# A change to a kernel

A Trainium2 kernel in raw Bass for eight cores. Each change is traced through the code before it is run; then its result is given, and at the end why.

## The inputs

From the reference program:

~~~python
kernel_name = 'mk_recurrent_d1_jaxref_2048_70be0d'
~~~

The reference program's inputs, by name, type and shape, before any split over the cores:

~~~text
L0_attn_x: float32 [4, 4096, 2048]
L0_attn_wq_down: float32 [1536, 2048]
L0_attn_wq_up: float32 [2048, 1536]
L0_attn_wq_rope: float32 [1024, 1536]
L0_attn_q_norm_w: float32 [1536]
L0_attn_wkv_down: float32 [512, 2048]
L0_attn_kv_norm_w: float32 [512]
L0_attn_wkv_up: float32 [4096, 512]
L0_attn_wk_rope: float32 [64, 2048]
L0_attn_wo: float32 [2048, 2048]
L0_ffn_gate_w: float32 [5632, 2048]
L0_ffn_up_w: float32 [5632, 2048]
L0_ffn_down_w: float32 [2048, 5632]
L0_ffn_gate_s: float32 [5632]
L0_ffn_up_s: float32 [5632]
L0_ffn_down_s: float32 [2048]
~~~

## The kernel

This version passes the check below. Parts that the changes do not touch are left out, as marked.

~~~python
import math
import numpy as np
import ml_dtypes
from contextlib import ExitStack
import concourse.bass as bass
import concourse.mybir as mybir
from concourse.bass_utils import run_bass_kernel_spmd
F32 = mybir.dt.float32
BF16 = mybir.dt.bfloat16
AF = mybir.ActivationFunctionType
ALU = mybir.AluOpType
AX = mybir.AxisListType
BF = ml_dtypes.bfloat16
B_, S, D = 4, 4096, 2048
NH, DN, DR, DV = 16, 128, 64, 128
QR, KVR, INTER = 1536, 512, 5632
NDC = D // 128
# ... lines 18 to 23 stand in the diff
THETA = 10000.0
OWN = S // 2
NB = OWN // 128
VS = 132
def _own_rows(par):
    return np.concatenate([np.arange(128) + (2 * i + par) * 128 for i in range(NB)])
# ... lines 30 to 33 left out
def _tiles(mat, rows, cols):
# ... lines 35 to 38 left out
def _prep(inputs):
# ... lines 40 to 68 left out
    for c in range(8):
        b, par = c // 2, c % 2
        own, oth = _own_rows(par), _own_rows(1 - par)
        rows = np.concatenate([own, oth])
# ... lines 73 to 85 left out
class Gate:
    def __init__(self, e):
        self.e = e
        self.passed = {}
    def wait_ge(self, sem, n):
        if n > self.passed.get(sem.name, 0):
            self.e.wait_ge(sem, n)
            self.passed[sem.name] = n
class Tally:
    def __init__(self, sem, step=1):
        self.sem, self.step, self.n = sem, step, 0
    def up(self, ins):
        ins.then_inc(self.sem, self.step)
        self.n += self.step
        return self.n
def rank(keys):
    return {k: i + 1 for i, k in enumerate(keys)}
def r3(ap2d, nchunks):
    return ap2d.rearrange("p (a f) -> p a f", a=nchunks)
LAG = 4
NP, NPT = 4, 6
# ... lines 107 to 112 stand in the diff
    ein = "ExternalInput"
    xk_d = dt("xk", [S, D], F32, ein)
    csk_d = dt("csk", [128, S], F32, ein)
    csq_d = dt("csq", [256, OWN], F32, ein)
    mask_d = dt("mask", [128, 256], BF16, ein)
    wqd_d = dt("wqd", [128, NDC * QR], F32, ein)
# ... lines 119 to 121 left out
    wup_d = dt("wup", [NH * 128, 20 * 128], F32, ein)
    wo_d = dt("woP", [4 * 128, NH * 512], F32, ein)
    gate_d = dt("gateP", [NIC * 128, D], F32, ein)
    up_d = dt("upP", [NIC * 128, D], F32, ein)
    down_d = dt("downP", [4 * 128, NIC * 512], F32, ein)
    qnw_d = dt("qnw", [128, NRQ], F32, ein)
    kvnw_d = dt("kvnw", [128, NRKV], F32, ein)
    gs_d = dt("gs", [128, NIC], F32, ein)
    us_d = dt("us", [128, NIC], F32, ein)
    ds_d = dt("ds", [128, D], F32, ein)
    i16_d = dt("ident16", [128, 128], BF16, ein)
    i32_d = dt("ident32", [128, 128], F32, ein)
    out_d = dt("out", [OWN, D], F32, "ExternalOutput")
    xnscr = dt("xnscr", [4 * 128, NDC * 512], BF16, "Internal")
    kvscr = dt("kvscr", [8 * 128, NRKV * 512], BF16, "Internal")
    qpscr = dt("qpscr", [8 * 128, OWN], BF16, "Internal")
    oscr = dt("oscr", [4 * 128, NH * 512], BF16, "Internal")
# ... lines 139 to 145 stand in the diff
        sems = lambda n, k: [sem(f"{n}{i}") for i in range(k)]
        i16 = sbt("i16", [128, 128], BF16)
        i32 = sbt("i32", [128, 128], F32)
# ... lines 149 to 157 stand in the diff
            sb = lambda n, sh, d: ctx.enter_context(nc.sbuf_tensor(n, sh, d))
            ps = lambda n, sh, d: ctx.enter_context(nc.psum_tensor(n, sh, d))
            wqd = sb("wqd_s", [128, NDC * QR], BF16)
            wkvd = sb("wkvd_s", [128, NDC * KVR], BF16)
            wkr = sb("wkr_s", [128, NDC * 128], BF16)
            qnw = sb("qnw_s", [128, NRQ], F32)
            kvnw = sb("kvnw_s", [128, NRKV], F32)
            xb = [sb(f"xb{i}", [128, D], F32) for i in range(2)]
            xn = [sb(f"xn{i}", [128, D], BF16) for i in range(2)]
            xt = [sb(f"xt{i}", [128, NDC * 512], BF16) for i in range(2)]
            st6 = [sb(f"st6_{i}", [128, 24], F32) for i in range(2)]
            mv = [sb(f"mv{i}", [128, 2], F32) for i in range(2)]
            ln = [sb(f"ln{i}", [128, 6], F32) for i in range(2)]
# ... lines 171 to 183 left out
            consts_in, kvw_in, qw_in = sem("a_consts_in"), sem("a_kvw_in"), sem("a_qw_in")
            x_in, xt_in, cs_in = sems("a_x_in", 2), sems("a_xt_in", 8), sems("a_cs_in", 2)
            xn_out, kv_out = sems("a_xn_out", 2), sem("a_kv_out")
            job_done, sum_done, bc_done = sem("a_job_done"), sem("a_sum_done"), sem("a_bc_done")
            ln_root, xn_done, sq_done = sem("a_ln_root"), sem("a_xn_done"), sem("a_sq_done")
            n_root, rb_done = sem("a_n_root"), sem("a_rb_done")
            add_done = sem("a_add_done")
            ones_set, var_inv, ln_set, freed = sem("a_ones_set"), sem("a_var_inv"), sem("a_ln_set"), sem("a_freed")
            kro_set, n_inv, u_read = sem("a_kro_set"), sem("a_n_inv"), sem("a_u_read")
# ... lines 193 to 491 left out
        sbc = lambda n, sh, d: cctx.enter_context(nc.sbuf_tensor(n, sh, d))
        kk, vv, qn, qp = [None] * 2, [None] * 2, [None] * 2, [None] * 2
        gw, uw = [None] * 2, [None] * 2
# ... lines 495 to 502 left out
        pads_set, hd_in, gu_in = sem("pads_set"), sems("hd_in", 2), sems("gu_in", 2)
        with ExitStack() as ctx:
            sb = lambda n, sh, d: ctx.enter_context(nc.sbuf_tensor(n, sh, d))
# ... lines 506 to 517 left out
            csq_in, wqr_in, qp_out = sem("r_csq_in"), sems("r_wqr_in", 4), sems("r_qp_out", 2)
            kv_in, wup_in, st_out = sems("r_kv_in", 8), sems("r_wup_in", 2), sems("r_st_out", 10)
            rot_mm, rot_set, rot_out = sem("r_rot_mm"), sem("r_rot_set"), sem("r_rot_out")
            piece_mm, act_copy, dve_copy, ones_v = sem("r_piece_mm"), sem("r_act_copy"), sem("r_dve_copy"), sem("r_ones_v")
# ... lines 522 to 527 left out
            def landing(m):
# ... lines 529 to 532 left out
                return r3(stv[k - 6][:], 8)[:, :, 0:128], r3(src[:], 8)
            def load_head(e, h):
                rows = slice(h * 128, (h + 1) * 128)
                i = h % 2
                e.dma_start(out=qn[i][:], in_=qscr[rows, :]).then_inc(hd_in[i], 16)
                for z in range(2):
                    row = ((h // 4) * 2 + z) * 128 + 32 * (h % 4)
                    e.dma_start(out=qp[i][z * 32:(z + 1) * 32, :], in_=qpscr[row:row + 32, :]).then_inc(hd_in[i], 16)
# ... lines 541 to 548 stand in the diff
                e.wait_ge(stage_done, ENGINES)
                for c in range(8):
                    e.dma_start(out=r3(kvcn[:], NRKV)[:, :, c * 512:(c + 1) * 512],
                                in_=r3(kvscr[c * 128:(c + 1) * 128, :], NRKV)).then_inc(kv_in[c], 16)
                for h in range(NH):
                    for k, (kind, c) in enumerate(PIECES):
                        copied(g, h * NPC + k)
                        rows = slice(h * 128, (h + 1) * 128)
                        if kind == "q":
                            dst, src = qscr[rows, c * 512:(c + 2) * 512], stg[k]
                        elif kind == "k":
                            dst, src = kscr[rows, c * 512:(c + 2) * 512], stg[k]
                        else:
                            dst, src = vscr[rows, c * 4 * VS:(c + 2) * 4 * VS], stv[k - 6]
                        e.dma_start(out=dst, in_=src[:]).then_inc(st_out[k], 16)
                        if k == 5:
                            for z in range(2):
                                row = ((h // 4) * 2 + z) * 128
# ... lines 567 to 569 left out
                for k in range(NPC):
                    g.wait_ge(st_out[k], 16 * NH)
                for z in range(2):
                    g.wait_ge(qp_out[z], 16 * NH)
# ... lines 574 to 608 left out
            def r_tensor(e):
                g = Gate(e)
                e.wait_ge(stage_done, ENGINES)
                for h in range(NH):
# ... lines 613 to 623 left out
                    for k, (kind, cc) in enumerate(PIECES):
                        m = h * NPC + k
                        copied(g, m - 3)
                        for z in range(2):
# ... lines 628 to 631 left out
                            if kind == "q":
                                for r in range(NRQ):
                                    mm = e.matmul(bk, W[:, (8 + r) * 128:(9 + r) * 128],
                                                  qraw[:, r * OWN + c * 512:r * OWN + (c + 1) * 512],
                                                  start=(r == 0), stop=(r == NRQ - 1))
                            elif kind == "k":
                                for r in range(NRKV):
                                    mm = e.matmul(bk, W[:, r * 128:(r + 1) * 128],
                                                  kvcn[:, r * S + c * 512:r * S + (c + 1) * 512],
                                                  start=(r == 0), stop=(r == NRKV - 1))
                            else:
                                for u in range(4):
                                    for r in range(NRKV):
                                        k0 = r * S + (c * 4 + u) * 128
                                        mm = e.matmul(bk[:, u * 128:(u + 1) * 128], kvcn[:, k0:k0 + 128],
# ... lines 647 to 653 left out
            def r_vec(e):
# ... lines 655 to 660 left out
                for h in range(NH):
# ... lines 662 to 666 left out
                    e.tensor_tensor(rp[0][:], E[:], cc, ALU.mult).then_inc(rot_set, 1)
                    e.tensor_tensor(rp[3][:], E[:], ss, ALU.mult).then_inc(rot_set, 1)
                    g.wait_ge(rot_mm, 2 * h + 2)
                    e.tensor_tensor(rp[1][:], O[:], ss, ALU.mult).then_inc(rot_set, 1)
                    e.tensor_tensor(rp[2][:], O[:], cc, ALU.mult).then_inc(rot_set, 1)
                    for k in range(1, NPC, 2):
                        m = h * NPC + k
                        dst, src = landing(m)
                        g.wait_ge(st_out[k], 16 * h)
                        g.wait_ge(piece_mm, m + 1)
                        e.tensor_copy(dst, src).then_inc(dve_copy, 1)
                g.wait_ge(rot_set, 4 * NH)
                g.wait_ge(dve_copy, NPC * NH // 2)
                e.nop().then_inc(stage_done, 1)
            @blk.scalar
            def r_scalar(e):
# ... lines 683 to 687 left out
                for h in range(NH):
                    for k in range(0, NPC, 2):
                        m = h * NPC + k
                        dst, src = landing(m)
                        g.wait_ge(st_out[k], 16 * h)
                        g.wait_ge(piece_mm, m + 1)
                        e.activation(dst, src, AF.Copy).then_inc(act_copy, 1)
                g.wait_ge(act_copy, NPC * NH // 2)
                g.wait_ge(csq_in, 32)
# ... lines 697 to 709 stand in the diff
            ps = lambda n, sh, d: ctx.enter_context(nc.psum_tensor(n, sh, d))
            pp = [sbc(f"pp{i}", [128, 1024], BF16) for i in range(NP)]
            pt = [sbc(f"pt{i}", [128, 1024], BF16) for i in range(NPT)]
            ost = [sbc(f"ost{i}", [128, OWN], BF16) for i in range(2)]
            ot = [sbc(f"ot{i}", [128, OWN], BF16) for i in range(2)]
            oacc = [sbc(f"oacc{i}", [128, VS], F32) for i in range(4)]
            nmx = [sbc(f"nmx{i}", [128, 1], F32) for i in range(8)]
            bia = [sbc(f"bia{i}", [128, 1], F32) for i in range(8)]
            fac = [sbc(f"fac{i}", [128, 1], F32) for i in range(8)]
            linv = [sbc(f"linv{i}", [128, 1], F32) for i in range(4)]
# ... lines 720 to 726 stand in the diff
            gu = sbc("gu", [128, NIC], F32)
            ps_s = [ps(f"ps_s{i}", [128, 1024], F32) for i in range(2)]
            ps_o = [ps(f"ps_o{i}", [128, 512], F32) for i in range(2)]
# ... lines 730 to 736 stand in the diff
            gu_mm, th_set, tg_set, h_set, gc_set = sem("b_gu_mm"), sem("b_th_set"), sem("b_tg_set"), sem("b_h_set"), sem("b_gc_set")
            UNITS = []
            for h in range(NH):
                for oi, i in enumerate(BORDER):
                    ns = i // 4 + 1
# ... lines 742 to 744 left out
            PER_H = NU // NH
            LASTU = {h: (h + 1) * PER_H - 1 for h in range(NH)}
            NGU = NIC * 4
            def width(i, s_, ns):
                return 512 if s_ < ns - 1 else 128 * (i % 4 + 1)
            def product_time(n):
                _, i, s_, ns, _ = UNITS[n]
# ... lines 752 to 790 left out
            def b_sync(e):
                g = Gate(e)
                e.wait_ge(stage_done, 2 * ENGINES)
                for ev_ in EVC:
                    if ev_[0] == "S":
                        n = ev_[1]
                        h, i, s_, ns, _ = UNITS[n]
# ... lines 798 to 802 left out
                    elif ev_[0] == "store" and ev_[1] < NH - 1 or ev_ == ("ot", NH - 1):
                        h = ev_[1]
                        g.wait_ge(o_set, (h + 1) * NB)
                        g.wait_ge(o_out[h % 2], 16 * (h // 2))
                        e.dma_start_transpose(out=r3(ot[h % 2][:], NB), in_=ost[h % 2][:]).then_inc(ot_in[h % 2], 16)
                for i in range(2):
                    g.wait_ge(ot_in[i], 16 * (NH // 2))
                e.nop().then_inc(stage_done, 1)
            @blk.gpsimd
            def b_gp(e):
                g = Gate(e)
                e.wait_ge(stage_done, 2 * ENGINES)
                load_gu(e, 1)
                e.memset(qp[1][64:128, :], 0.0).then_inc(pads_set, 1)
                g.wait_ge(pads_set, 2)
                def store_o(h):
# ... lines 819 to 824 stand in the diff
                        h, i = row // NB, BORDER[row % NB]
                        if row % NB == 0:
                            g.wait_ge(ot_in[h % 2], 16 * (h // 2))
                        g.wait_ge(inv_set, row + 1)
                        g.wait_ge(o_set, row)
                        e.tensor_scalar(ost[h % 2][:, i * 128:(i + 1) * 128], oacc[row % 4][:, 0:128],
                                        linv[row % 4][:], None, ALU.mult, ALU.bypass).then_inc(o_set, 1)
                    elif ev_[0] == "load":
                        h = ev_[1]
                        if h >= 2:
                            g.wait_ge(pv_done, LASTU[h - 2] + 1)
                        load_head(e, h)
                    elif ev_[0] == "store" and ev_[1] >= 1:
                        store_o(ev_[1] - 1)
                    elif ev_[0] == "U":
# ... lines 840 to 860 stand in the diff
                g = Gate(e)
                e.wait_ge(stage_done, 2 * ENGINES)
                for ev_ in EVC:
                    if ev_[0] == "S":
                        n = ev_[1]
                        h, i, s_, ns, _ = UNITS[n]
# ... lines 867 to 872 left out
                        P = r3(ps_s[n % 2][:], 2)
                        diag = s_ == ns - 1
                        qs = slice(i * 128, (i + 1) * 128)
                        ks = [slice(z * OWN + s_ * 512, z * OWN + s_ * 512 + w) for z in range(2)]
# ... lines 877 to 879 left out
                        for z in range(2):
                            mm = e.matmul(P[:, z, 0:w], qp[h % 2][:, qs], kro[:, ks[z]],
                                          start=False, stop=not diag, skip_group_check=True)
                        if diag:
                            for z in range(2):
                                mm = e.matmul(P[:, z, w - 128:w], i16[:], mask[:, z * 128:(z + 1) * 128],
                                              start=False, stop=True, skip_group_check=True)
                        mm.then_inc(sc_done, 1)
                    elif ev_[0] == "PV":
                        n = ev_[1]
                        h, i, s_, ns, _ = UNITS[n]
# ... lines 891 to 895 left out
                        for j in range(2 * nt):
                            kt = (j // nt) * NB + s_ * 4 + j % nt
                            mm = e.matmul(ps_o[n % 2][:, 0:129], pt[n % NPT][:, j * 128:(j + 1) * 128],
                                          V[:, kt, 0:129], start=(j == 0), stop=(j == 2 * nt - 1))
                        mm.then_inc(pv_done, 1)
                    elif ev_[0] in ("G", "U"):
                        u = ev_[1]
                        i, hf = u // 4, u % 4
                        if ev_[0] == "G":
# ... lines 905 to 907 left out
                            bk, W = ps_g, gw[i % 2]
                        else:
                            g.wait_ge(h_set, u)
                            bk, W = ps_u, uw[i % 2]
                        for dc in range(NDC):
                            mm = e.matmul(bk[:], W[:, dc * 128:(dc + 1) * 128], xc[hf][:, dc * 512:(dc + 1) * 512],
# ... lines 914 to 919 left out
            def b_vec(e):
# ... lines 921 to 923 left out
                e.tensor_scalar(gh[:], gs[:], 0.5, None, ALU.mult, ALU.bypass).then_inc(gc_set, 1)
                g.wait_ge(gc_set, 1)
                e.tensor_tensor(gu[:], gh[:], us[:], ALU.mult).then_inc(gc_set, 1)
                g.wait_ge(gc_set, 2)
                for ev_ in EVC:
                    if ev_[0] == "S":
                        n = ev_[1]
                        h, i, s_, ns, _ = UNITS[n]
# ... lines 932 to 934 left out
                        e.tensor_reduce(nmx[n % 8][:], r3(ps_s[n % 2][:], 2)[:, :, 0:w], AX.XY, ALU.max,
                                        negate=True)._wait_ge(sc_done, n + 1).then_inc(max_set, 1)
# ... lines 937 to 942 left out
                        b._wait_ge(max_set, n + 1).then_inc(bia_set, 1)
                    elif ev_[0] == "merge":
                        n = ev_[1]
                        h, i, s_, ns, row = UNITS[n]
                        A = oacc[row % 4]
                        O = ps_o[n % 2]
                        if s_ == 0:
                            g.wait_ge(o_set, row - 3)
                            e.tensor_copy(A[:, 0:129], O[:, 0:129])._wait_ge(pv_done, n + 1).then_inc(merged, 1)
                        else:
                            g.wait_ge(act_done, FAC[n])
                            g.wait_ge(merged, n)
                            e.scalar_tensor_tensor(A[:, 0:129], A[:, 0:129], fac[n % 8][:], O[:, 0:129],
                                                   ALU.mult, ALU.add)._wait_ge(pv_done, n + 1).then_inc(merged, 1)
                        if s_ == ns - 1:
# ... lines 958 to 971 stand in the diff
                g.wait_ge(h_set, NGU)
                e.nop().then_inc(stage_done, 1)
            @blk.scalar
            def b_scalar(e):
                g = Gate(e)
                e.wait_ge(stage_done, 2 * ENGINES)
                for out_, in_ in ((gs, gs_d), (us, us_d)):
                    e.dma_start(out=out_[:], in_=in_).then_inc(gs_in, 16)
# ... lines 980 to 982 left out
                for ev_ in EVC:
                    if ev_[0] == "S":
                        n = ev_[1]
                        h, i, s_, ns, _ = UNITS[n]
# ... lines 987 to 989 left out
                        e.activation(r3(pp[n % NP][:, 0:2 * w], 2), r3(ps_s[n % 2][:], 2)[:, :, 0:w], AF.Exp,
                                     bias=bia[n % 8][:], scale=scq[:, i:i + 1])._wait_ge(
                                         bia_set, n + 1).then_inc(act_done, 1)
                        if s_ > 0:
                            g.wait_ge(merged, n - 7)
                            e.activation(fac[n % 8][:], bia[(n - 1) % 8][:], AF.Exp, bias=bia[n % 8][:],
                                         scale=-1.0).then_inc(act_done, 1)
# ... lines 997 to 1003 stand in the diff
                for c in range(4):
# ... lines 1005 to 1140 stand in the diff
    maps, metas = _prep(inputs)
    if "nc" not in _BUILD_CACHE:
        _BUILD_CACHE["nc"] = build()
    nc = _BUILD_CACHE["nc"]
    res = run_bass_kernel_spmd(nc, maps, core_ids=list(range(8)))
    y = np.empty((B_, S, D), dtype=np.float32)
# ... lines 1147 to 1149 left out
~~~

## The check

Each version is built for the chip and then run in the instruction-level simulator with its race detector on. The run must end, and the outputs must be finite and agree with the reference within bounds. A version can fail by a data race, a semaphore race, a deadlock, NaN or inf, wrong values, a read of memory that it has not written, or a refusal by the build. The simulator fills memory that was never written with NaN and refuses most reads of bytes that still belong to an earlier tile.

## Change 1, to the kernel above

~~~diff
--- before.py
+++ after.py
@@ -18,6 +18,7 @@
 NRQ = QR // 128
 NRKV = KVR // 128
 NIC = INTER // 128
+NHC = NIC // 2
 SCALE = 1.0 / math.sqrt(DN + DR)
 EPS_LN, EPS_RMS = 1e-5, 1e-6
 NEG = -1.0e30
@@ -107,6 +108,8 @@
 BORDER = [15, 0, 14, 1, 13, 2, 12, 3, 11, 4, 10, 5, 9, 6, 8, 7]
 CSEQ = [0, 4, 1, 5, 2, 6, 3, 7]
 ENGINES = 5
+IORD = [i + z * NHC for i in range(NHC) for z in range(2)]
+A11, A12, A22, S1, S2, S3, S4 = range(7)
 def build():
     nc = bass.Bass("TRN2", target_bir_lowering=False)
     dt = lambda name, shape, dtype, kind: nc.dram_tensor(name, shape, dtype, kind=kind).ap()
@@ -139,7 +142,7 @@
     qscr = dt("qscr", [NH * 128, OWN], BF16, "Internal")
     kscr = dt("kscr", [NH * 128, S], BF16, "Internal")
     vscr = dt("vscr", [NH * 128, 32 * VS], BF16, "Internal")
-    hscr = dt("hscr", [2 * 128, NIC * 1024], BF16, "Internal")
+    hscr = dt("hscr", [7 * 128, NHC * 1024], BF16, "Internal")
     with ExitStack() as gctx:
         sbt = lambda n, sh, d: gctx.enter_context(nc.sbuf_tensor(n, sh, d))
         sem = lambda n: gctx.enter_context(nc.semaphore(n))
@@ -149,9 +152,10 @@
         ones = sbt("ones", [128, 128], F32)
         mask = sbt("mask_s", [128, 256], BF16)
         scq = sbt("scq", [128, NB], F32)
-        kro = sbt("kro", [128, S], BF16)
         stage_done = sem("stage_done")
         blk = gctx.enter_context(nc.Block())
+        kctx = gctx.enter_context(ExitStack())
+        kro = kctx.enter_context(nc.sbuf_tensor("kro", [128, S], BF16))
         rctx = gctx.enter_context(ExitStack())
         qraw = rctx.enter_context(nc.sbuf_tensor("qraw", [128, NRQ * OWN], BF16, side="right"))
         with ExitStack() as ctx:
@@ -541,8 +545,9 @@
                 e.dma_start(out=kk[i][:], in_=kscr[rows, :]).then_inc(hd_in[i], 16)
                 e.dma_start(out=vv[i][:], in_=vscr[rows, :]).then_inc(hd_in[i], 16)
             def load_gu(e, i):
-                e.dma_start(out=gw[i % 2][:], in_=gate_d[i * 128:(i + 1) * 128, :]).then_inc(gu_in[i % 2], 16)
-                e.dma_start(out=uw[i % 2][:], in_=up_d[i * 128:(i + 1) * 128, :]).then_inc(gu_in[i % 2], 16)
+                r0 = IORD[i] * 128
+                e.dma_start(out=gw[i % 2][:], in_=gate_d[r0:r0 + 128, :]).then_inc(gu_in[i % 2], 16)
+                e.dma_start(out=uw[i % 2][:], in_=up_d[r0:r0 + 128, :]).then_inc(gu_in[i % 2], 16)
             @blk.sync
             def r_sync(e):
                 g = Gate(e)
@@ -697,13 +702,15 @@
                 e.nop().then_inc(stage_done, 1)
         rctx.close()
         dctx = gctx.enter_context(ExitStack())
-        dw = [dctx.enter_context(nc.sbuf_tensor(f"dw{i}", [128, 4 * 512], BF16, side="right")) for i in range(4)]
-        dw_in = sems("d_dw_in", 4)
-        def load_dw(e, q):
-            blk_, pc = q // 11, q % 11
-            db = blk_ % 4
-            e.dma_start(out=dw[q % 4][:], in_=down_d[db * 128:(db + 1) * 128, pc * 2048:(pc + 1) * 2048]).then_inc(
-                dw_in[q % 4], 16)
+        PIECE = [(0, 4), (4, 10), (10, 16), (16, 22)]
+        NPI = len(PIECE)
+        PIECE_OF = {ic: k for k, (a, b) in enumerate(PIECE) for ic in range(a, b)}
+        b11 = [dctx.enter_context(nc.sbuf_tensor(f"b11_{k}", [128, (PIECE[k][1] - PIECE[k][0]) * 512], BF16, side="right"))
+               for k in range(2)]
+        b11_in = sems("d_b11_in", NPI)
+        def load_piece(e, tile, sem_, db, half, k):
+            a, b = (half * NHC + ic for ic in PIECE[k])
+            e.dma_start(out=tile[k][:], in_=down_d[db * 128:(db + 1) * 128, a * 512:b * 512]).then_inc(sem_, 16)
         with ExitStack() as ctx:
             head_tiles(1)
             sb = lambda n, sh, d: ctx.enter_context(nc.sbuf_tensor(n, sh, d))
@@ -720,7 +727,8 @@
             xc = [sbc(f"xc{i}", [128, NDC * 512], BF16) for i in range(4)]
             th = [sbc(f"th{i}", [128, 512], F32) for i in range(2)]
             tg = sbc("tg", [128, 512], F32)
-            hst = [sbc(f"hst{i}", [128, 1024], BF16) for i in range(3)]
+            hst = [sbc(f"hst{i}", [128, 1024], BF16) for i in range(4)]
+            hs2, hs3 = sbc("hs2", [128, 1024], BF16), sbc("hs3", [128, 1024], BF16)
             gs = sbc("gs_s", [128, NIC], F32)
             us = sbc("us_s", [128, NIC], F32)
             gh = sbc("gh", [128, NIC], F32)
@@ -730,7 +738,7 @@
             ps_g = ps("ps_g", [128, 512], F32)
             ps_u = ps("ps_u", [128, 512], F32)
             p_in, xc_in, gs_in = sems("b_p_in", NPT), sems("b_xc_in", 4), sem("b_gs_in")
-            ot_in, o_out, h_out = sems("b_ot_in", 2), sems("b_o_out", 2), sems("b_h_out", 3)
+            ot_in, o_out, h_out, hs_set = sems("b_ot_in", 2), sems("b_o_out", 2), sems("b_h_out", 7), sem("b_hs_set")
             sc_done, pv_done, act_done = sem("b_sc_done"), sem("b_pv_done"), sem("b_act_done")
             max_set, bia_set, merged, inv_set = sem("b_max_set"), sem("b_bia_set"), sem("b_merged"), sem("b_inv_set")
             o_set = sem("b_o_set")
@@ -819,6 +827,30 @@
                     g.wait_ge(ot_in[h % 2], 16 * (h // 2 + 1))
                     dst = oscr.rearrange("(g p) (h f) -> p g h f", p=128, h=NH)
                     e.dma_start(out=dst[:, :, h, :], in_=r3(ot[h % 2][:], 4)).then_inc(o_out[h % 2], 16)
+                def put_h(j, quad, tile):
+                    e.dma_start(out=hscr[j * 128:(j + 1) * 128, quad * 1024:(quad + 1) * 1024],
+                                in_=tile[:]).then_inc(h_out[j], 16)
+                def store_h(quad, k):
+                    if k != 1:
+                        put_h((A11, None, A12, A22)[k], quad, hst[k])
+                def store_sums(quad):
+                    n = 4 * quad
+                    a11, a21, a12, a22 = hst
+                    g.wait_ge(h_out[S3], 16 * quad)
+                    e.tensor_tensor(hs3[:], a11[:], a21[:], ALU.subtract).then_inc(hs_set, 1)
+                    g.wait_ge(hs_set, n + 1)
+                    put_h(S3, quad, hs3)
+                    e.tensor_tensor(a21[:], a21[:], a22[:], ALU.add).then_inc(hs_set, 1)
+                    g.wait_ge(hs_set, n + 2)
+                    put_h(S1, quad, a21)
+                    g.wait_ge(h_out[S2], 16 * quad)
+                    e.tensor_tensor(hs2[:], a21[:], a11[:], ALU.subtract).then_inc(hs_set, 1)
+                    g.wait_ge(hs_set, n + 3)
+                    put_h(S2, quad, hs2)
+                    g.wait_ge(h_out[A11], 16 * (quad + 1))
+                    e.tensor_tensor(a11[:], a12[:], hs2[:], ALU.subtract).then_inc(hs_set, 1)
+                    g.wait_ge(hs_set, n + 4)
+                    put_h(S4, quad, a11)
                 for ev_ in EVC:
                     if ev_[0] == "norm":
                         row = ev_[1]
@@ -840,21 +872,21 @@
                         u = ev_[1]
                         i, hf = u // 4, u % 4
                         if hf % 2 == 1:
-                            t = u // 2
                             g.wait_ge(h_set, u + 1)
-                            e.dma_start(out=hscr[(hf // 2) * 128:(hf // 2 + 1) * 128, i * 1024:(i + 1) * 1024],
-                                        in_=hst[t % 3][:]).then_inc(h_out[t % 3], 16)
+                            store_h(u // 8, u // 2 % 4)
+                        if hf == 3 and i % 2 == 1:
+                            store_sums(u // 8)
                         if hf == 3 and i + 2 < NIC:
                             load_gu(e, i + 2)
-                        if hf == 3 and i >= NIC - 4:
-                            load_dw(e, i - (NIC - 4))
+                        if hf == 3 and i >= NIC - 2:
+                            load_piece(e, b11, b11_in[i - (NIC - 2)], 0, 0, i - (NIC - 2))
                 if NH % 2 == 0:
                     store_o(NH - 2)
                 store_o(NH - 1)
                 for i in range(2):
                     g.wait_ge(o_out[i], 16 * (NH // 2))
-                for t in range(3):
-                    g.wait_ge(h_out[t], 16 * len(range(t, NGU // 2, 3)))
+                for j in range(7):
+                    g.wait_ge(h_out[j], 16 * NHC)
                 e.nop().then_inc(stage_done, 1)
             @blk.tensor
             def b_tensor(e):
@@ -958,14 +990,15 @@
                             e.reciprocal(linv[row % 4][:], A[:, 128:129])._wait_ge(merged, n + 1).then_inc(inv_set, 1)
                     elif ev_[0] == "U":
                         u = ev_[1]
-                        i, t = u // 4, u // 2
+                        i, quad, k = IORD[u // 4], u // 8, u // 2 % 4
                         g.wait_ge(th_set, u + 1)
                         g.wait_ge(h_set, u)
                         e.scalar_tensor_tensor(tg[:], th[u % 2][:], 1.0, ps_g[:], ALU.add, ALU.mult).then_inc(tg_set, 1)
                         if u % 2 == 0:
-                            g.wait_ge(h_out[t % 3], 16 * (t // 3))
+                            g.wait_ge(h_out[(S4, S1, A12, A22)[k]], 16 * quad)
+                            g.wait_ge(hs_set, 4 * quad)
                         g.wait_ge(tg_set, u + 1)
-                        e.scalar_tensor_tensor(hst[t % 3][:, (u % 2) * 512:(u % 2 + 1) * 512], ps_u[:], gu[:, i:i + 1],
+                        e.scalar_tensor_tensor(hst[k][:, (u % 2) * 512:(u % 2 + 1) * 512], ps_u[:], gu[:, i:i + 1],
                                                tg[:], ALU.mult, ALU.mult)._wait_ge(gu_mm, 2 * u + 2).then_inc(h_set, 1)
                 g.wait_ge(merged, NU)
                 g.wait_ge(inv_set, NH * NB)
@@ -997,7 +1030,7 @@
                     elif ev_[0] == "G":
                         u = ev_[1]
                         g.wait_ge(tg_set, u - 1)
-                        e.activation(th[u % 2][:], ps_g[:], AF.Tanh, scale=gh[:, u // 4:u // 4 + 1])._wait_ge(
+                        e.activation(th[u % 2][:], ps_g[:], AF.Tanh, scale=gh[:, IORD[u // 4]:IORD[u // 4] + 1])._wait_ge(
                             gu_mm, 2 * u + 1).then_inc(th_set, 1)
                 g.wait_ge(act_done, n_act)
                 g.wait_ge(th_set, NGU)
@@ -1005,136 +1038,296 @@
                     g.wait_ge(xc_in[c], 16)
                 e.nop().then_inc(stage_done, 1)
         cctx.close()
+        kctx.close()
         with ExitStack() as ctx:
             sb = lambda n, sh, d: ctx.enter_context(nc.sbuf_tensor(n, sh, d))
             ps = lambda n, sh, d: ctx.enter_context(nc.psum_tensor(n, sh, d))
-            hdn = sb("hdn", [128, NIC * 1024], BF16)
-            oc = [sb(f"oc{i}", [128, NH * 512], BF16) for i in range(2)]
+            piece = lambda n, ks: [sb(f"{n}_{k}", [128, (PIECE[k][1] - PIECE[k][0]) * 512], BF16) for k in ks]
+            b11 = b11 + piece("b11", range(2, NPI))
+            b12, b21, b22 = (piece(n, range(NPI)) for n in ("b12", "b21", "b22"))
+            NA = 10
+            ar = [sb(f"ar{i}", [128, 1024], BF16) for i in range(NA)]
+            oc = [sb(f"oc{i}", [128, NH * 256], BF16) for i in range(2)]
             wo = sb("wo_s", [128, NH * 512], BF16)
             ds = sb("ds_s", [128, D], F32)
-            yt = [sb(f"yt{i}", [128, 512], F32) for i in range(8)]
+            ya, yb, yc = ([sb(f"y{z}{i}", [128, 512], F32) for i in range(8)] for z in "abc")
             xo = [sb(f"xo{i}", [128, 512], F32) for i in range(4)]
             bk = [ps(f"bk{i}", [128, 512], F32) for i in range(8)]
-            ds_in, oc_in, wo_in, hd2_in = sem("d_ds_in"), sems("d_oc_in", 2), sem("d_wo_in"), sems("d_hdn_in", 11)
+            b12_in, b21_in, b22_in = sem("d_b12_in"), sem("d_b21_in"), sem("d_b22_in")
+            ds_in, wo_in, oc_in, ar_in = sem("d_ds_in"), sem("d_wo_in"), sems("d_oc_in", 2), sems("d_ar_in", NA)
             xo_in, out_out = sems("d_xo_in", 4), sems("d_out_out", 8)
-            d_mm, w_mm, dw_used = sem("d_d_mm"), sem("d_w_mm"), sem("d_dw_used")
-            y_set, t_set, r_set, fin = sem("d_y_set"), sem("d_t_set"), sem("d_r_set"), sem("d_fin")
-            def used(g, q):
-                b_, j = q // 11, q % 11
-                if j == 10:
-                    g.wait_ge(d_mm, 8 * b_ + 8)
+            bank_mm, ar_used = sem("d_bank_mm"), sem("d_ar_used")
+            p1_kept, bank_read, b_set = sem("d_p1_kept"), sem("d_bank_read"), sem("d_b_set")
+            y_set, silu_set, fin = sem("d_y_set"), sem("d_silu_set"), sem("d_fin")
+            GROUPS = [(0, 4)] + [(a, a + 2) for a in range(4, 18, 2)] + [(18, 22)]
+            NG = len(GROUPS)
+            LEFT = {"P1": A11, "P2": A12, "P3": S4, "P4": A22, "P5": S1, "P6": S2, "P7": S3}
+            RIGHT = {"P1": b11, "P2": b21, "P3": b22, "P4": b21, "P5": b11, "P6": b11, "P7": b12}
+            RIGHT_SUM = {"P6": "T2", "P7": "T3", "P4": "T4", "P5": "T1"}
+            OPENS = ("P1", "P6", "P5")
+            PASSES = ["P1", "P2", "W11", "P6", "P7", "P4", "W21", "P5", "P3", "W22", "W12"]
+            STEPS = [(p, name) for p in range(2) for name in PASSES]
+            HOLD = {"W11": yb, "W21": ya, "W22": yc, "W12": yb}
+            BANK = rank([(p, name, tt) for p, name in STEPS for tt in range(8)])
+            READ = rank([(p, name, tt) for p, name in STEPS if name not in ("P1", "P2") for tt in range(8)])
+            USED = rank([(p, name, gi) for p, name in STEPS if name[0] == "P" for gi in range(NG - 1)])
+            BSET = rank([(p, t, c) for p in range(2) for t in ("T3", "T2", "T4", "T1") for c in range(NHC // 2)])
+            YS = rank([(p, w, tt) for p in range(2) for w in ("W11", "W21", "W22", "W12") for tt in range(8)])
+            CHUNK = {k: i for i, k in enumerate((p, name, ic) for p, name in STEPS if name[0] == "P" for ic in range(NHC))}
+            GROUP_OF = {ic: gi for gi, (a, b) in enumerate(GROUPS) for ic in range(a, b)}
+            CHUNKS = list(CHUNK)
+            OC = {k: i for i, k in enumerate((p, name, pr) for p, name in STEPS if name[0] == "W" for pr in range(4))}
+            OCS = list(OC)
+            BEFORE = {k: STEPS[i - 1] for i, k in enumerate(STEPS) if i > 0}
+            def cols(p, w):
+                db = p + (2 if w[2] == "2" else 0)
+                return slice(db * 512, (db + 1) * 512)
+            def rows(w, tt):
+                r0 = (1024 if w[1] == "2" else 0) + tt * 128
+                return slice(r0, r0 + 128)
+            def two(tile, c):
+                k = PIECE_OF[2 * c]
+                a = (2 * c - PIECE[k][0]) * 512
+                return tile[k][:, a:a + 1024]
+            def one(tile, ic):
+                k = PIECE_OF[ic]
+                a = (ic - PIECE[k][0]) * 512
+                return tile[k][:, a:a + 512]
+            def used(g, p, name, gi):
+                if gi < NG - 1:
+                    g.wait_ge(ar_used, USED[p, name, gi])
                 else:
-                    g.wait_ge(dw_used, 10 * b_ + j + 1)
-            def place(k):
-                b_, tt = k // 8, k % 8
-                row = (b_ // 4) * 1024 + tt * 128
-                return slice(row, row + 128), slice((b_ % 4) * 512, (b_ % 4 + 1) * 512)
+                    g.wait_ge(bank_mm, BANK[p, name, 7])
+            def passed(g, p, name):
+                g.wait_ge(bank_mm, BANK[p, name, 7])
             @blk.sync
             def c_sync(e):
                 g = Gate(e)
                 e.wait_ge(stage_done, 3 * ENGINES)
-                for g2 in range(2):
-                    for j in range(11):
-                        if g2 == 1:
-                            used(g, 33 + j)
-                        e.dma_start(out=hdn[:, j * 4096:(j + 1) * 4096],
-                                    in_=hscr[g2 * 128:(g2 + 1) * 128, j * 4096:(j + 1) * 4096]).then_inc(hd2_in[j], 16)
-                    for k in range(0, 24) if g2 == 0 else range(24, 64):
-                        rows, cols = place(k)
-                        g.wait_ge(fin, k + 1)
-                        e.dma_start(out=out_d[rows, cols], in_=yt[k % 8][:]).then_inc(out_out[k % 8], 16)
-                for i in range(8):
-                    e.wait_ge(out_out[i], 16 * 8)
+                for p, name in STEPS:
+                    if name[0] == "P":
+                        j = LEFT[name]
+                        for ic in range(NHC):
+                            n = CHUNK[p, name, ic]
+                            if n >= NA:
+                                pp_, pn, pic = CHUNKS[n - NA]
+                                used(g, pp_, pn, GROUP_OF[pic])
+                            e.dma_start(out=ar[n % NA][:], in_=hscr[j * 128:(j + 1) * 128, ic * 1024:(ic + 1) * 1024]).then_inc(
+                                ar_in[n % NA], 16)
+                    else:
+                        for pr in range(4):
+                            n = OC[p, name, pr]
+                            gq, f = (2 if name[1] == "2" else 0) + pr // 2, (pr % 2) * 256
+                            if n >= 2:
+                                op, ow, opr = OCS[n - 2]
+                                g.wait_ge(bank_mm, BANK[op, ow, 2 * opr + 1])
+                            e.dma_start(out=r3(oc[n % 2][:], NH),
+                                        in_=r3(oscr[gq * 128:(gq + 1) * 128, :], NH)[:, :, f:f + 256]).then_inc(
+                                            oc_in[n % 2], 16)
             @blk.gpsimd
             def c_gp(e):
                 g = Gate(e)
                 e.wait_ge(stage_done, 3 * ENGINES)
-                def load_wo(b_, z):
-                    db = b_ % 4
-                    g.wait_ge(w_mm, 8 * b_)
-                    e.dma_start(out=wo[:, z * 2048:(z + 1) * 2048],
-                                in_=wo_d[db * 128:(db + 1) * 128, z * 2048:(z + 1) * 2048]).then_inc(wo_in, 16)
-                for q in range(4, 88):
-                    used(g, q - 4)
-                    load_dw(e, q)
-                    if (q - 4) % 11 in (1, 3, 5, 6):
-                        load_wo((q - 4) // 11, (1, 3, 5, 6).index((q - 4) % 11))
+                def load_wo(db):
+                    for z in range(4):
+                        e.dma_start(out=wo[:, z * 2048:(z + 1) * 2048],
+                                    in_=wo_d[db * 128:(db + 1) * 128, z * 2048:(z + 1) * 2048]).then_inc(wo_in, 16)
+                for k in range(2, NPI):
+                    load_piece(e, b11, b11_in[k], 0, 0, k)
+                for k in range(NPI):
+                    load_piece(e, b21, b21_in, 0, 1, k)
+                for k in range(NPI):
+                    load_piece(e, b12, b12_in, 2, 0, k)
+                    load_piece(e, b22, b22_in, 2, 1, k)
+                load_wo(0)
+                passed(g, 0, "P7")
+                for k in range(NPI):
+                    load_piece(e, b12, b12_in, 3, 0, k)
+                passed(g, 0, "P4")
+                for k in range(NPI):
+                    load_piece(e, b21, b21_in, 1, 1, k)
+                passed(g, 0, "W21")
+                load_wo(2)
+                passed(g, 0, "P5")
+                for k in range(NPI):
+                    load_piece(e, b11, b11_in[k], 1, 0, k)
+                passed(g, 0, "P3")
+                for k in range(NPI):
+                    load_piece(e, b22, b22_in, 3, 1, k)
+                passed(g, 0, "W12")
+                load_wo(1)
+                passed(g, 1, "W21")
+                load_wo(3)
             @blk.tensor
             def c_tensor(e):
                 g = Gate(e)
                 e.wait_ge(stage_done, 3 * ENGINES)
-                for b_ in range(8):
-                    g2 = b_ // 4
-                    for ic in range(NIC):
-                        q = b_ * 11 + ic // 4
-                        if ic % 4 == 0:
-                            g.wait_ge(dw_in[q % 4], 16 * (q // 4 + 1))
-                            g.wait_ge(hd2_in[ic // 4], 16 * (g2 + 1))
+                def bank_ready(p, name, tt):
+                    if (p, name) in BEFORE:
+                        q, prev = BEFORE[p, name]
+                        if prev == "P1":
+                            g.wait_ge(p1_kept, 8 * q + tt + 1)
+                        elif prev == "P2":
+                            g.wait_ge(y_set, YS[q, "W11", tt])
+                        else:
+                            g.wait_ge(bank_read, READ[q, prev, tt])
+                for p, name in STEPS:
+                    if name[0] == "P":
+                        for gi, (a, b) in enumerate(GROUPS):
+                            for ic in range(a, b):
+                                n = CHUNK[p, name, ic]
+                                g.wait_ge(ar_in[n % NA], 16 * (n // NA + 1))
+                                if name == "P1":
+                                    g.wait_ge(b11_in[PIECE_OF[ic]], 16 * (p + 1))
+                                elif name == "P2":
+                                    g.wait_ge(b21_in, 16 * NPI * (p + 1))
+                                elif name == "P3":
+                                    g.wait_ge(b22_in, 16 * NPI * (p + 1))
+                                else:
+                                    g.wait_ge(b_set, BSET[p, RIGHT_SUM[name], ic // 2])
+                            for tt in range(8):
+                                if a == 0:
+                                    bank_ready(p, name, tt)
+                                for ic in range(a, b):
+                                    n = CHUNK[p, name, ic]
+                                    mm = e.matmul(bk[tt][:], ar[n % NA][:, tt * 128:(tt + 1) * 128], one(RIGHT[name], ic),
+                                                  start=(name in OPENS and ic == 0), stop=(ic == NHC - 1),
+                                                  skip_group_check=True)
+                                if b == NHC:
+                                    mm.then_inc(bank_mm, 1)
+                            if b < NHC:
+                                mm.then_inc(ar_used, 1)
+                    else:
+                        g.wait_ge(wo_in, 64 * (2 * p + (2 if name[2] == "2" else 1)))
                         for tt in range(8):
-                            if ic == 0:
-                                g.wait_ge(r_set, 8 * (b_ - 1) + tt + 1)
-                            mm = e.matmul(bk[tt][:], hdn[:, ic * 1024 + tt * 128:ic * 1024 + (tt + 1) * 128],
-                                          dw[q % 4][:, (ic % 4) * 512:(ic % 4 + 1) * 512],
-                                          start=(ic == 0), stop=(ic == NIC - 1))
-                            if ic == NIC - 1:
-                                mm.then_inc(d_mm, 1)
-                        if ic % 4 == 3 and ic < NIC - 1:
-                            mm.then_inc(dw_used, 1)
-                    g.wait_ge(wo_in, 64 * (b_ + 1))
-                    for tt in range(8):
-                        g.wait_ge(oc_in[tt // 4], 16 * (g2 + 1))
-                        g.wait_ge(y_set, 8 * b_ + tt + 1)
-                        for hh in range(NH):
-                            mm = e.matmul(bk[tt][:], oc[tt // 4][:, hh * 512 + (tt % 4) * 128:hh * 512 + (tt % 4 + 1) * 128],
-                                          wo[:, hh * 512:(hh + 1) * 512], start=(hh == 0), stop=(hh == NH - 1))
-                        mm.then_inc(w_mm, 1)
+                            n = OC[p, name, tt // 2]
+                            g.wait_ge(oc_in[n % 2], 16 * (n // 2 + 1))
+                            bank_ready(p, name, tt)
+                            for hh in range(NH):
+                                f = hh * 256 + (tt % 2) * 128
+                                mm = e.matmul(bk[tt][:], oc[n % 2][:, f:f + 128], wo[:, hh * 512:(hh + 1) * 512],
+                                              start=(hh == 0), stop=(hh == NH - 1), skip_group_check=True)
+                            mm.then_inc(bank_mm, 1)
             @blk.vector
             def c_vec(e):
                 g = Gate(e)
                 e.wait_ge(stage_done, 3 * ENGINES)
                 g.wait_ge(ds_in, 16)
-                for b_ in range(8):
-                    k0, db = 8 * b_, b_ % 4
+                def put(p, t, c, dst, in0, in1, op):
+                    g.wait_ge(b_set, BSET[p, t, c] - 1)
+                    e.tensor_tensor(two(dst, c), two(in0, c), two(in1, c), op).then_inc(b_set, 1)
+                def t3(p, c):
+                    g.wait_ge(b12_in, 16 * NPI * (p + 1))
+                    g.wait_ge(b22_in, 16 * NPI * (p + 1))
+                    put(p, "T3", c, b12, b22, b12, ALU.subtract)
+                def t2(p, c):
+                    passed(g, p, "P1")
+                    g.wait_ge(b_set, BSET[p, "T3", c])
+                    put(p, "T2", c, b11, b12, b11, ALU.add)
+                def t4(p, c):
+                    passed(g, p, "P2")
+                    g.wait_ge(b_set, BSET[p, "T2", c])
+                    put(p, "T4", c, b21, b21, b11, ALU.subtract)
+                def t1(p, c):
+                    passed(g, p, "P6")
+                    g.wait_ge(b_set, BSET[p, "T4", c])
+                    put(p, "T1", c, b11, b22, b11, ALU.subtract)
+                def add_kept(p, name, tt, out_, kept):
+                    if name in ("P6", "P7"):
+                        g.wait_ge(out_out[tt], 16 * (4 * p + 1))
+                    if name in ("P5", "P3"):
+                        g.wait_ge(bank_read, READ[p, "P7" if name == "P5" else "P6", tt])
+                    else:
+                        g.wait_ge(p1_kept, 8 * p + tt + 1)
+                    g.wait_ge(bank_mm, BANK[p, name, tt])
+                    e.tensor_tensor(out_[tt][:], bk[tt][:], kept[tt][:], ALU.add).then_inc(bank_read, 1)
+                def scale(p, name, w, tt):
+                    Y = HOLD[w][tt]
+                    g.wait_ge(bank_read, READ[p, name, tt])
+                    e.tensor_tensor(Y[:], Y[:], ds[:, cols(p, w)], ALU.mult).then_inc(y_set, 1)
+                def finish(p, w, tt):
+                    Y = HOLD[w][tt]
+                    k = YS[p, w, tt]
+                    g.wait_ge(silu_set, k)
+                    g.wait_ge(bank_mm, BANK[p, w, tt])
+                    e.tensor_tensor(Y[:], bk[tt][:], Y[:], ALU.mult).then_inc(bank_read, 1)
+                    g.wait_ge(xo_in[(k - 1) % 4], 16 * ((k - 1) // 4 + 1))
+                    g.wait_ge(bank_read, READ[p, w, tt])
+                    e.tensor_tensor(Y[:], Y[:], xo[(k - 1) % 4][:], ALU.add).then_inc(fin, 1)
+                def added(p, name, w):
+                    for tt in range(9):
+                        if tt < 8:
+                            add_kept(p, name, tt, HOLD[w], HOLD[w])
+                        if tt > 0:
+                            scale(p, name, w, tt - 1)
+                C2 = NHC // 2
+                for p in range(2):
+                    for c in range(C2):
+                        t3(p, c)
+                    for c in range(C2):
+                        t2(p, c)
                     for tt in range(8):
-                        g.wait_ge(out_out[tt], 16 * b_)
-                        g.wait_ge(d_mm, k0 + tt + 1)
-                        e.tensor_tensor(yt[tt][:], bk[tt][:], ds[:, db * 512:(db + 1) * 512],
-                                        ALU.mult).then_inc(y_set, 1)
+                        g.wait_ge(out_out[tt], 64 * p)
+                        g.wait_ge(bank_mm, BANK[p, "P2", tt])
+                        e.tensor_tensor(yb[tt][:], bk[tt][:], ds[:, cols(p, "W11")], ALU.mult).then_inc(y_set, 1)
                     for tt in range(8):
-                        k = k0 + tt
-                        g.wait_ge(t_set, k + 1)
-                        g.wait_ge(w_mm, k + 1)
-                        e.tensor_tensor(yt[tt][:], bk[tt][:], yt[tt][:], ALU.mult).then_inc(r_set, 1)
-                        g.wait_ge(xo_in[k % 4], 16 * (k // 4 + 1))
-                        g.wait_ge(r_set, k + 1)
-                        e.tensor_tensor(yt[tt][:], yt[tt][:], xo[k % 4][:], ALU.add).then_inc(fin, 1)
+                        for c in range(2 * tt, min(2 * tt + 2, C2)):
+                            t4(p, c)
+                        finish(p, "W11", tt)
+                    for tt in range(8):
+                        add_kept(p, "P6", tt, yb, ya)
+                    for c in range(C2):
+                        t1(p, c)
+                    for tt in range(8):
+                        add_kept(p, "P7", tt, yc, ya)
+                    added(p, "P4", "W21")
+                    for tt in range(8):
+                        finish(p, "W21", tt)
+                    added(p, "P5", "W22")
+                    added(p, "P3", "W12")
+                    for w in ("W22", "W12"):
+                        for tt in range(8):
+                            finish(p, w, tt)
             @blk.scalar
             def c_scalar(e):
                 g = Gate(e)
                 e.wait_ge(stage_done, 3 * ENGINES)
+                KEYS = list(YS)
                 def load_x(k):
-                    rows, cols = place(k)
-                    g.wait_ge(fin, k - 3)
-                    e.dma_start(out=xo[k % 4][:], in_=xk_d[rows, cols]).then_inc(xo_in[k % 4], 16)
-                def load_oc(gq):
-                    e.dma_start(out=oc[gq % 2][:], in_=oscr[gq * 128:(gq + 1) * 128, :]).then_inc(oc_in[gq % 2], 16)
+                    p, w, tt = KEYS[k]
+                    if k >= 4:
+                        g.wait_ge(fin, k - 3)
+                    e.dma_start(out=xo[k % 4][:], in_=xk_d[rows(w, tt), cols(p, w)]).then_inc(xo_in[k % 4], 16)
+                def silu(p, w):
+                    for tt in range(8):
+                        Y = HOLD[w][tt]
+                        g.wait_ge(y_set, YS[p, w, tt])
+                        e.activation(Y[:], Y[:], AF.Silu).then_inc(silu_set, 1)
+                def store(p, w):
+                    for tt in range(8):
+                        k = YS[p, w, tt]
+                        g.wait_ge(fin, k)
+                        e.dma_start(out=out_d[rows(w, tt), cols(p, w)], in_=HOLD[w][tt][:]).then_inc(out_out[tt], 16)
+                        if k + 3 < 64:
+                            load_x(k + 3)
                 e.dma_start(out=ds[:], in_=ds_d).then_inc(ds_in, 16)
-                load_oc(0)
-                load_oc(1)
                 for k in range(4):
                     load_x(k)
-                for b_ in range(8):
-                    k0 = 8 * b_
+                for p in range(2):
                     for tt in range(8):
-                        g.wait_ge(y_set, k0 + tt + 1)
-                        e.activation(yt[tt][:], yt[tt][:], AF.Silu).then_inc(t_set, 1)
-                    for tt in range(8):
-                        if k0 + tt + 4 < 64:
-                            load_x(k0 + tt + 4)
-                    if b_ == 3:
-                        g.wait_ge(w_mm, 32)
-                        load_oc(2)
-                        load_oc(3)
+                        g.wait_ge(out_out[tt], 64 * p)
+                        g.wait_ge(bank_mm, BANK[p, "P1", tt])
+                        e.activation(ya[tt][:], bk[tt][:], AF.Copy).then_inc(p1_kept, 1)
+                    silu(p, "W11")
+                    store(p, "W11")
+                    silu(p, "W21")
+                    store(p, "W21")
+                    silu(p, "W22")
+                    silu(p, "W12")
+                    store(p, "W22")
+                    store(p, "W12")
+                for tt in range(8):
+                    e.wait_ge(out_out[tt], 16 * 8)
     return nc
 _BUILD_CACHE = {}
 def kernel(**inputs):
~~~

### Trace

**Step 1. Hunks in order.**
- `NHC = 22`, `IORD`, and row ids `A11..S4` = 0..6 are added.
- `hscr` becomes [896, 22*1024].
- `kro` moves to its own stack, `kctx`.
- `load_gu` takes rows by `IORD`.
- `dw`/`load_dw` give way to `b11` pieces 0,1 (right side) and `load_piece`.
- `hst` has four tiles; `hs2`, `hs3`, `h_out[7]`, `hs_set` are new.
- The Pool engine gains `store_h` and `store_sums`.
- `b_vec` and `b_scalar` reindex by `IORD`.
- The last stage becomes a seven-product scheme with new tiles, semaphores and loops.

**Step 2. Does stage B still fit, and is `kro` freed safely?** `hst` +2048, `hs2`+`hs3` +4096: left grows 6144 B. Right: `dw` was 4*4096 = 16384; `b11` 0,1 is 4096+6144 = 10240, down 6144. The net is zero. `kro` still follows `scq` on the left. It closes after `cctx`, and the next users of its bytes wait `stage_done` 15.

**Step 3. Last stage in bytes per partition.** Four B tiles at 22528: 90112. `ar` 20480, `oc` 16384, `wo` 16384, `ds` 8192, 24 y tiles 49152, `xo` 8192: 208896. Globals `i16` 256, `i32` 512, `ones` 512, `mask` 512, `scq` 64: 1856. Sum 210752. The Trainium skill gives 224 KiB less 16 KiB of descriptor scratch, about 208 KiB. That leaves about 2,100 B; it fits, if narrowly. PSUM: eight tiles of 2 KiB fill exactly eight banks.

**Step 4. Quad indexing.** For u = 8q..8q+7, `u // 4` is 2q then 2q+1, so `IORD` gives q then q+22. k = `u // 2 % 4`: 0 is low inner/first tokens, 1 low inner/second tokens, 2 and 3 the high inner half. This is `a11, a21, a12, a22 = hst`. `gu` and `gh` columns and the weight rows use the same `IORD`. The last u = 175 gives q = 21, inner 43.

**Step 5. Can Vector overwrite `hst` while Pool or a DMA reads it?** Quad 1 starts with u=8, k=0: waits `h_out[S4]` 16 and `hs_set` 4. `a11` last leaves through the S4 store, so it is free. k=1 waits S1's store, and `hs_set` 4 covers the S2 read of `a21`. k=2 and k=3 wait A12 and A22 stores, and `hs_set` 4 covers the sums' reads. The odd u follows the same wait. Closed.

**Step 6. `store_sums` inside.** It runs at u = 8q+7 after `h_set` u+1, so all four tiles are written. `hs3` waits the old S3 store. `a21 += a22` has no pending DMA on `a21`, since `if k != 1` skips it. `hs2 = a21 - a11` follows `hs_set` n+2 and the old S2 store. `a11 = a12 - hs2` waits A11's store, 16*(q+1), and n+3. Each put follows its own count. Pool touches only SBUF, partition for partition.

Could Pool and Vector wait on each other? Vector at u=8q+8 waits Pool's work of u=8q+7, which needs only Vector's earlier `h_set` and Pool's own DMAs. The construction of `EVC` is left out, but both engines walk it in order. Every `h_out[j]` ends at 16*22, as the tail demands.

**Step 7. Algebra.** S1=A21+A22, S2=S1-A11, S3=A11-A21, S4=A12-S2. T3=B22-B12; T2=T3+B11; `b21` becomes B21-T2; T1=B22-T2. C11=P1+P2. `yb`=P6+P1. `yc`=(P6+P7)+P1, which needs P7 to accumulate on P6; `OPENS` has P6 but not P7, right. C21=(P6+P7+P4)+P1, with P4's sign absorbed in B21-T2. C22=P5+`yc`. C12=(P5+P3)+`yb`. All four are the Winograd identities. Sums rounded to bf16 add some error; no bound is printed.

**Step 8. PSUM bits.** P1 starts, P2 runs with `start=False` on the same 512 columns, whose bits are set; it adds. W11 restarts the bank. The mid-group read of P6 comes after `bank_mm`, and P7 waits `bank_read` of P6, a synchronised read. P2 waits `p1_kept` from ScalarE. W11 waits `y_set`. No two engines meet on a bank.

**Step 9. Do rank tables match issue order?** `bank_read`: Vector runs W11, P6, P7, P4, W21, P5, P3, W22, W12, which is `STEPS` less P1 and P2. `y_set`: W11, W21, W22, W12, as `YS`. `b_set`: T3, T2, T4, T1; the T4 interleave covers c = 0..10 by tt = 5. `silu_set` and `fin` keep the `YS` order.

**Step 10. `ar` ring.** Groups: (0,4), seven pairs, (18,22); NG = 9. `ar_used` rises for gi 0..7, and the last group uses `bank_mm` tt=7. Chunk 10 takes slot 0 after group 0; chunk 25 (P2, ic 3) follows ic 15 of P1, group (14,16). A group needs at most 4 of 10 slots, so no ring lock. `ar_in` 16*(n//10+1) has one DMA in flight per slot.

**Step 11. B reloads.** `b12` after P7, and T2's read is implied by P6's `b_set` wait; `b21` after P4; `b11` after P5; `b22` after P3, with T3 and T1 earlier. Counts 64 then 128 on `b12_in`, `b21_in` and `b22_in`, 16 then 32 on each `b11_in`. In-place T2 waits P1, T4 waits P2, T1 waits P6. Blocks: db p and p+2, halves 0/1, agree with `cols`. `wo` order 0, 2, 1, 3 meets 64, 128, 192, 256. The casts go through gpsimd, as DMA casting requires.

**Step 12. y tiles, `oc` and `xo`.** P6 writes `yb` after `out_out` 16*(4p+1); W21's store cannot be issued before that wait, so the count is unambiguous. In p=1, `ya` and `yb` wait 64. `yc` waits more than 64. Load index k+3 waits `fin` k, freeing its slot; k=60 loads 63. Before finish W22, indices 16..19 are present; 20 comes from store W22, behind both silus, whose inputs Vector made earlier. `oc` n=2 waits W11's tt=1 and n=3 its tt=3, then Sync proceeds to P6. ScalarE ends on 128 = 8 stores.

**Step 13. Weighing.** No fault was met. The riskiest new access is the reuse of `a11` for S4, closed by `g.wait_ge(h_out[A11], 16 * (quad + 1))` and by Vector's S4 wait. What remains open is bf16 accuracy and the margin of about 2,100 B. The forecast is a pass.

Verdict before the run: it passes the check (chance of passing: 83 in 100).

### Result

The version passed the check. It also gave the right result on a Trainium2 chip.

## Why change 1 passed

A near version deadlocked:

~~~text
DeadlockException: Deadlock detected!
simulate(): machine quiescent with 5 timeline(s) still parked — deadlock:
  Core 0: DVE waits for an instruction of its own.
  Core 0: DVE is stuck at I-38731 (EventSemaphore, just before kernel.py:1218): d_b_set (Sem250) is 23 and must be >= 30. DVE I-38732 (TensorTensor, kernel.py:1218) would add 1, but comes 1 instruction after this wait, on the same engine; 64 more instructions would add to it.
[cut]
~~~

From that version to this one:

~~~diff
--- before.py
+++ after.py
@@ -1272,7 +1272,6 @@
                         e.tensor_tensor(yb[tt][:], bk[tt][:], ds[:, cols(p, "W11")], ALU.mult).then_inc(y_set, 1)
                     for tt in range(8):
-                        t4(p, tt)
-                        if tt < C2 - 8:
-                            t4(p, 8 + tt)
+                        for c in range(2 * tt, min(2 * tt + 2, C2)):
+                            t4(p, c)
                         finish(p, "W11", tt)
                     for tt in range(8):
~~~

It could most easily have broken in the Vector engine's waits on its own counter. `put` does `g.wait_ge(b_set, BSET[p, t, c] - 1)` before adding 1, so each B sum may be issued only when every lower rank has already been issued and finished. This rule comes from the code. `BSET` ranks T3 as 1..11, T2 as 12..22, T4 as 23..33 and T1 as 34..44 in the first half, with c ascending inside each.

The near version issued `t4(p, tt)` and then `t4(p, 8 + tt)`. At tt=0 the first raises `b_set` to 23. The second is T4 with c=8, rank 31, so it waits for 30. Ranks 24 to 30 come from c=1..7, later on the same in-order queue. The message says the same: `d_b_set (Sem250) is 23 and must be >= 30`, and the TensorTensor that would add comes one instruction after the wait.

The present loop, `for c in range(2 * tt, min(2 * tt + 2, C2))`, gives 0,1, then 2,3, up to 10 alone at tt=5: ranks 23 to 33 in order, each waiting for the one just issued. `finish` sits between them but adds nothing to `b_set`. The simulator pass covers this order; the separate chip run also gave the right result.

The trace in hindsight. The forecast was right. Step 9 decided it: it compared the rank tables with issue order and found that the T4 interleave covers c = 0..10 by tt = 5. The near version also covers every c; what it broke was the order, with c = 8 issued right after c = 0. It did not spell out that `put` waits on its own engine's count, nor name this as the riskiest place; the last step chose the reuse of `a11` instead. Step 6 rested on the left-out construction of `EVC` for the Pool and Vector order. The result settles both doubts left open in step 13: the bf16 sums stay within the check's bounds, and the allocation with about 2,100 B to spare by the trace's sum builds.

To carry over. When instructions on one in-order engine wait for a rank in a precomputed order, list the issue order of every interleaved loop, first trips included, and confirm that the ranks rise one by one; a higher rank issued early waits for increments queued behind it.
